# A change to a kernel

A Trainium2 kernel in raw Bass. Each change is traced through the code before it is run; then its result is given, and at the end why.

## The inputs

From the reference program:

~~~python
kernel_name = 'mk_gnn_resnorm_d2_gnn_r32_5a5948'
~~~

The reference program's inputs, by name, type and shape:

~~~text
x: float32 [3125, 32]
src: int32 [103125]
dst: int32 [103125]
edge_attr_16: float32 [103125, 16]
L0_gnn_Wf1: float32 [80, 64]
L0_gnn_bf1: float32 [64]
L0_gnn_Wf2: float32 [64, 64]
L0_gnn_bf2: float32 [64]
L0_gnn_Wn1: float32 [64, 64]
L0_gnn_bn1: float32 [64]
L0_gnn_Wn2: float32 [64, 32]
L0_gnn_bn2: float32 [32]
L1_gnn_W: float32 [64, 32]
L1_gnn_b: float32 [32]
~~~

## The kernel

This version passes the check below. Parts that the changes do not touch are left out, as marked.

~~~python
import concourse.bass as bass
from concourse import mybir
from contextlib import ExitStack
P = 128
N, F = 3125, 32
E, FE = 103125, 16
HID = 64
NB = 25
NP = NB * P
NPS = NP + P
PAD_NODE = N
TRASH = N + 1
CHUNKS = [(j, min(4, NB - j)) for j in range(0, NB, 4)]
HALVES = [(0, 12), (12, 13)]
G = 4
GS = 6
CS = G * GS
ES = CS * P
NS = -(-E // ES)
NG = NS * GS
EP = NS * ES
HW = HID + 1
SW = F + 1
R = 3
PARTS = 3
XW = PARTS * F
BY_PE = (3, 4, 5)
WIDE = len(BY_PE) * G * P
SHARED = 2
WIDE1 = WIDE - SHARED * P
HOT = 8
PIECES = {2: range(0, 5), 3: range(5, 10), 4: range(10, 15), 5: range(15, 20), 0: range(20, NB)}
EARLY = (2, 3, 4, 5)
TC = 102
EPS = 1e-5
FULLX = N // NB
ELAST = E - (NS - 1) * ES
FULLE, RESTE = ELAST // CS, ELAST % CS
# ... lines 39 to 41 left out
def build(nc, x, src, dst, ea, Wf1, bf1, Wf2, bf2, Wn1, bn1, Wn2, bn2, W, b, out):
    fp32, i32, u32 = mybir.dt.float32, mybir.dt.int32, mybir.dt.uint32
    u16, bf16 = mybir.dt.uint16, mybir.dt.bfloat16
    ALU, ACT, AX = mybir.AluOpType, mybir.ActivationFunctionType, mybir.AxisListType.X
    ds = bass.ds
    SRC, DST = 0, 1
    ctx = ExitStack()
    with ctx:
        def sb(name, shape, dt=fp32):
            return ctx.enter_context(nc.sbuf_tensor(name, shape, dt))
        def pb(name, shape):
            return ctx.enter_context(nc.psum_tensor(name, shape, fp32))
        def sem(name):
            return ctx.enter_context(nc.semaphore(name))
        ends_list = [nc.dram_tensor(f"ends_list{i}", (EP,), u16).ap() for i in range(2)]
        row_table = [nc.dram_tensor(f"row_table{i}", (NP, 2 * HID), fp32).ap() for i in range(2)]
        x1_table = nc.dram_tensor("x1_table", (NP, F), fp32).ap()
        hid_sum = [nc.dram_tensor(f"hid_sum{i}", (NPS, HW), fp32).ap() for i in range(G)]
        nei_sum = [nc.dram_tensor(f"nei_sum{i}", (NPS, SW), fp32).ap() for i in range(G)]
# ... lines 61 to 105 left out
        reach = sb("reach", [P, 4])
        flag = sb("flag", [1, 1], i32)
        ends_bc = [sb(f"ends_bc{i}", [P, 2, ES], u16) for i in range(2)]
        ea_in = [sb(f"ea_in{r}", [P, G, FE]) for r in range(R)]
# ... lines 110 to 116 left out
        def ring(at, depth, width):
            return no_hots[:, at:at + depth * G * width].rearrange("p (r c f) -> p r c f", r=depth, c=G)
# ... lines 119 to 137 left out
        def two(room, rows, at):
            return room[0:rows, at:at + 8 * P].rearrange("k (a n) -> k a n", a=2)
# ... lines 140 to 145 left out
        ps_more = pb("ps_more", [P, 512])
        ps_win = pb("ps_win", [P, 512])
        ps_src = ps_dd[DST] + [ps_more]
        ps_src1 = (ps_src, ps_pre + ps_dd[SRC][0:1])
        def hot_slot(j):
            return j % HOT if j < NB - 1 else HOT
        EA_T = 512 - P
        def x1T(windows):
            return xT if windows else nT
# ... lines 155 to 176 left out
        s_winz = sem("window_bank_zeroed")
        s_flag = sem("flag_made")
        s_ea = [sem(f"ea_landed{r}") for r in range(R)]
        s_win_in = sem("win_rows_landed")
# ... lines 181 to 240 left out
        W_DMAS = 2 * G + 2 + 1 + 1 + 2 + 3 + 2 * PARTS
        NC = len(CHUNKS)
        ENDS_AT = 3
        def plan(windows):
            mine = [g for g in range(GS) if not (windows and g in BY_PE)]
            return mine, R
        def bc_rows(side, s):
            return ends_list[side][ds(s * ES, ES)].rearrange("(a n) -> a n", a=1).to_broadcast([P, ES])
        block = ctx.enter_context(nc.Block())
        @block.sync
        def _(sp):
# ... lines 252 to 264 left out
            def write_rows(side, j0, j1):
                lo = 2 * HID * (1 - side)
                sp.dma_start(row_table[side].rearrange("(p j) f -> p j f", j=NB)[:, j0:j1, :],
                             tables[:, j0:j1, lo:lo + 2 * HID]).then_inc(s_tab[side], 16)
            def write_list(side):
                sp.wait_ge(s_endsTc, 2 * (side + 1))
                sp.dma_start(ends_list[side].rearrange("(t r p) -> r t p", r=TC, p=P), ends_T[side][:, :, :]).then_inc(s_list, 16)
# ... lines 272 to 282 left out
            sp.wait_ge(s_list, 32)
            sp.wait_ge(s_flag, 1)
            fast = sp.value_load(flag[0:1, 0:1], min_val=0, max_val=1)
            def program(windows):
                if windows:
                    sp.wait_ge(s_base, 1)
                def load_ea(n, s, g):
                    sp.wait_ge(s_T, n + 1)
                    cols = slice(g * G, (g + 1) * G)
                    if isinstance(s, int) and s == NS - 1:
                        first, rest = s * ES, min(G, RESTE - g * G)
                        sp.dma_start(ea_in[g % R][0:FULLE, :, :],
# ... lines 295 to 301 left out
                def load_window(s):
                    if windows:
                        first = sp.value_load(base_i[0:1, ds(s, 1)], min_val=0, max_val=NP - P)
                        sp.dma_start(win_rows[:, ds(s % 2, 1), :].rearrange("p a f -> p (a f)"),
                                     row_table[DST][ds(first, P), :]).then_inc(s_win_in, 16)
                def load_ends(s):
                    for side in range(2):
                        sp.dma_start(ends_bc[side][:, ds(s % 2, 1), :].rearrange("p a e -> p (a e)"),
                                     bc_rows(side, s)).then_inc(s_bc[side], 16)
                def supertile(s, first=False):
                    for g in range(GS):
                        load_ea(s * GS + g, s, g)
                        if g == 3 and not (isinstance(s, int) and s == NS - 1):
                            sp.wait_ge(s_pre, s * GS + 1)
                            sp.wait_ge(s_prep, s * GS + 1)
                            load_window(s + 1)
                            load_ends(s + 1)
                load_ends(0)
                if windows:
                    sp.wait_ge(s_tab[DST], 32)
                load_window(0)
                with sp.Fori(0, NS - 1) as s:
                    supertile(s)
                supertile(NS - 1)
                puts = NG if windows else 2 * NG
                for h, (j0, nj) in enumerate(HALVES):
                    for t in range(G):
                        sp.wait_ge(s_put[t], 16 * (1 + puts))
                        sp.dma_start(parts[:, t, j0:j0 + nj, :],
                                     hid_sum[t][0:NP, :].rearrange("(p j) f -> p j f", j=NB)[:, j0:j0 + nj, :]).then_inc(s_parts[h], 16)
                sp.wait_ge(s_x1, 1)
                sp.dma_start(x1_table.rearrange("(p j) f -> p j f", j=NB), x1[:, :, :]).then_inc(s_x1t, 16)
                again = SRC if windows else DST
                sp.wait_ge(s_n[7], NC)
                if windows:
                    sp.wait_ge(s_one, NS * NB)
                sp.dma_start(ends_bc[again][:, 0, :], bc_rows(again, 0)).then_inc(s_bc[again], 16)
                with sp.Fori(1, NS) as s:
                    if windows:
                        sp.wait_ge(s_one1, (s - 1) * NB + 1)
                    else:
                        sp.wait_ge(s_mask1, (s - 1) * GS + 1)
                    sp.dma_start(ends_bc[again][:, ds(s % 2, 1), :].rearrange("p a e -> p (a e)"), bc_rows(again, s)).then_inc(s_bc[again], 16)
                if not windows:
                    for t in range(G):
                        sp.wait_ge(s_put1[t], 16 * (1 + NG))
                        sp.dma_start(parts[:, t, :, 0:SW], nei_sum[t][0:NP, :].rearrange("(p j) f -> p j f", j=NB)).then_inc(s_parts1, 16)
                sp.wait_ge(s_x1t, 16)
                sp.wait_ge(s_y, 1)
                sp.dma_start(out.rearrange("(p j) f -> p j f", j=NB), y[0:FULLX, :, :]).then_inc(s_out, 16)
                sp.wait_ge(s_out, 16)
            with sp.If(fast == 1):
                program(True)
            with sp.Else():
                program(False)
        @block.gpsimd
        def _(pool):
            nc.gpsimd.iota(row_i[:, :], pattern=[[1, P]], base=0, channel_multiplier=0).then_inc(s_iota, 1)
            nc.gpsimd.iota(col_i[:, :], pattern=[[0, 1]], base=0, channel_multiplier=1).then_inc(s_iota, 1)
            nc.gpsimd.iota(node_i[:, :], pattern=[[1, NB]], base=0, channel_multiplier=NB).then_inc(s_iota, 1)
            pool.wait_ge(s_zero, 1)
            for t in range(G):
                pool.dma_start(hid_sum[t].rearrange("(p j) f -> p (j f)", p=P), zrow[:, 0:NPS // P * HW]).then_inc(s_put[t], 16)
            pool.wait_ge(s_tab[SRC], 32)
            for t in range(G):
                pool.wait_ge(s_put[t], 16)
            pool.wait_ge(s_flag, 1)
            fast = pool.value_load(flag[0:1, 0:1], min_val=0, max_val=1)
            def program(windows):
                sides = (SRC,) if windows else (SRC, DST)
                if not windows:
                    pool.wait_ge(s_tab[DST], 32)
                    for t in range(G):
                        pool.dma_start(nei_sum[t].rearrange("(p j) f -> p (j f)", p=P), zrow[:, 0:NPS // P * SW]).then_inc(s_put1[t], 16)
                    for t in range(G):
                        pool.wait_ge(s_put1[t], 16)
                mine, depth = plan(windows)
                k_mine = len(mine)
                def gather(m, o, columns=range(G)):
                    pool.wait_ge(s_idx, m + 1)
                    pool.nop(nofuse=True)
                    for side in sides:
                        for c in columns:
                            pool.indirect_dma_start(
                                out=got[side][:, o % depth, c, :], out_offset=None, in_=row_table[side],
                                in_offset=bass.IndirectOffsetOnAxis(ap=get_idx[side][o % depth][:, c:c + 1], axis=0))\
                                .then_inc(s_got[side][o % depth][c], 16)
                def scatter(n, g):
                    pool.wait_ge(s_sums, n + 1)
                    pool.wait_ge(s_prep, n + 1)
                    for c in range(G):
                        pool.wait_ge(s_put[c], 16 * (len(sides) * n + 1))
                    pool.nop(nofuse=True).then_inc(s_sums_free, 1)
                    for j, side in enumerate(sides):
                        for c in range(G):
                            if j:
                                pool.wait_ge(s_put[c], 16 * (len(sides) * n + 2))
                                pool.nop(nofuse=True)
                            pool.indirect_dma_start(
                                out=hid_sum[c], in_=sums[side][:, g % 2, c, :], in_offset=None,
                                out_offset=bass.IndirectOffsetOnAxis(ap=put_idx[side][g][:, c:c + 1], axis=0),
                                compute_op=ALU.add).then_inc(s_put[c], 16)
                pool.sem_inc(s_sums_free, 1)
                lead = depth - 1
                halves = (range(0, G // 2), range(G // 2, G))
                def first(gather):
                    for o in range(lead):
                        gather(o, o)
                    if windows:
                        gather(lead, lead, halves[0])
                first(gather)
                def step1(s, g):
                    last = isinstance(s, int) and s == NS - 1
                    if g == 0:
                        gather1(s * (R + 1) + R - 1, R - 1, halves[1])
                        if not (isinstance(s, int) and s == 0):
                            pool.wait_ge(s_B1, R + (s - 1) * GS + R + 1)
                        gather1(s * (R + 1) + R, R, range(SHARED))
                    elif not last:
                        o = (g - 1) // 2
                        pool.wait_ge(s_B1, R + s * GS + o + 1)
                        gather1((s + 1) * (R + 1) + o, o, halves[(g - 1) % 2])
                def step(s, g, gather, scatter):
                    if windows:
                        if g == 0:
                            gather(s * k_mine + lead, lead, halves[1])
                        elif not (isinstance(s, int) and s == NS - 1):
                            o = (g - 1) // 2
                            gather((s + 1) * k_mine + o, o, halves[(g - 1) % 2])
                    elif g in mine:
                        o = mine.index(g)
                        if not (isinstance(s, int) and o + lead >= k_mine):
                            gather(s * k_mine + o + lead, (o + lead) % k_mine)
                    if scatter:
                        scatter(s * GS + g, g)
                with pool.Fori(0, NS - 1) as s:
                    for g in range(GS):
                        step(s, g, gather, scatter)
                for g in range(GS):
                    step(NS - 1, g, gather, scatter)
                pool.wait_ge(s_x1t, 16)
                if not windows:
                    pool.sem_inc(s_sums1_free, 1)
                def gather1(m, o, columns=range(G)):
                    pool.wait_ge(s_idx1, m + 1)
                    o = o if windows else o % depth
                    pool.nop(nofuse=True)
                    for c in columns:
                        pool.indirect_dma_start(
                            out=got1[:, o, c, 0:F], out_offset=None, in_=x1_table,
                            in_offset=bass.IndirectOffsetOnAxis(ap=get_idx[SRC][o][:, c:c + 1], axis=0))\
                            .then_inc(s_got1[o][c], 16)
                def scatter1(n, g):
                    pool.wait_ge(s_sums1, n + 1 + 2)
                    pool.wait_ge(s_prep1, n + 1)
                    for c in range(G):
                        pool.wait_ge(s_put1[c], 16 * (n + 1))
                    pool.nop(nofuse=True).then_inc(s_sums1_free, 1)
                    for c in range(G):
                        pool.indirect_dma_start(
                            out=nei_sum[c], in_=sums[DST][:, g % 2, c, 0:SW], in_offset=None,
                            out_offset=bass.IndirectOffsetOnAxis(ap=put_idx[DST][g][:, c:c + 1], axis=0),
                            compute_op=ALU.add).then_inc(s_put1[c], 16)
                first(gather1)
                for g in range(GS):
                    step1(0, g) if windows else step(0, g, gather1, scatter1)
                with pool.Fori(1, NS - 1) as s:
                    for g in range(GS):
                        step1(s, g) if windows else step(s, g, gather1, scatter1)
                for g in range(GS):
                    step1(NS - 1, g) if windows else step(NS - 1, g, gather1, scatter1)
            with pool.If(fast == 1):
                program(True)
            with pool.Else():
                program(False)
        @block.scalar
        def _(act):
            def copy_xT(q):
                act.wait_ge(s_xT, q + 1)
                w = CHUNKS[q][1] * P
                nc.scalar.activation(xT[0:F, q % 2, 0:w], (ps_more, ps_win)[q % 2][0:F, 0:w], ACT.Copy).then_inc(s_xTc, 1)
            both = Wf1[0:2 * F, :].rearrange("(k r) f -> r k f", k=2)
            act.dma_start(Wends[0:F, 0:2 * HID].rearrange("r (k f) -> r k f", k=2), both).then_inc(s_we, 16)
            for k in range(2):
                act.dma_start(Wends[0:F, (2 + k) * HID:(3 + k) * HID], Wf1[F * (1 - k):F * (2 - k), :]).then_inc(s_we, 16)
            act.wait_ge(s_zero, 1)
            for k in range(2):
                act.dma_start(Wends[F:F + 1, k * HID:(k + 1) * HID], bf1.rearrange("(a n) -> a n", a=1)).then_inc(s_we, 16)
            def row(vector):
                return vector.rearrange("(a n) -> a n", a=1)
            C = Wf1[2 * F:2 * F + FE, :]
            weights = [(Wn1s[:, :], Wn1), (bn1s[:, :], bn1.rearrange("(n a) -> n a", a=1)),
                       (Wf2b[0:HID, :], Wf2), (Wf2b[HID:HW, :], row(bf2)), (Wn2b[0:HID, :], Wn2), (Wn2b[HID:HID + 1, :], row(bn2)),
                       (Wself[0:F, :], W[0:F, :]), (Wself[F:F + 1, :], row(b)), (Wnei[0:F, 0:F], W[F:2 * F, :])]
            for k in range(2):
                weights += [(Cblk[c * FE:(c + 1) * FE, c, k * HID:(k + 1) * HID], C) for c in range(G)]
                weights += [(Wsrc[t * F:(t + 1) * F, k * HID:(k + 1) * HID], Wf1[F * (1 - k):F * (2 - k), :])
                            for t in range(PARTS)]
            assert len(weights) == W_DMAS
            copy_xT(0)
            for q, (j0, nj) in enumerate(CHUNKS):
                if q + 1 < NC:
                    copy_xT(q + 1)
                for to, weight in weights[4 * q:4 * q + 4]:
                    act.dma_start(to, weight).then_inc(s_w, 16)
                if nj > 2:
                    act.wait_ge(s_rows, q + 1)
                    nc.scalar.activation(tables[:, j0 + 2:j0 + nj, :],
                                         (ps_pre[1], ps_dd[SRC][1])[q % 2][:, 0:(nj - 2) * 4 * HID]
                                         .rearrange("p (j f) -> p j f", f=4 * HID), ACT.Copy).then_inc(s_rowsa, 1)
                if q - ENDS_AT in (SRC, DST):
                    side = q - ENDS_AT
                    for h in range(2):
                        act.wait_ge(s_endsT, 2 * side + h + 1)
                        nc.scalar.activation(ends_T[side][:, 4 * h:4 * h + 4, :],
                                             ps_dd[DST][h][0:TC, :].rearrange("r (t p) -> r t p", t=4), ACT.Copy).then_inc(s_endsTc, 1)
            act.wait_ge(s_flag, 1)
            fast = act.value_load(flag[0:1, 0:1], min_val=0, max_val=1)
            def program(windows):
                sides = (SRC,) if windows else (SRC, DST)
                def copy_eaT(n, g):
                    act.wait_ge(s_T, R + n + 1)
                    nc.scalar.activation(eaT[:, g % R, :], ps_dd[SRC][(g + 1) % 2][0:G * FE, EA_T:512], ACT.Copy).then_inc(s_Tc, 1)
                mine, depth = plan(windows)
                k_mine = len(mine)
                def relu(n, s, g):
                    if g in mine:
                        act.wait_ge(s_add, s * k_mine + mine.index(g) + 1)
                        before = pre_sum[:, g % 2, :]
                    else:
                        act.wait_ge(s_pre, n + 1)
                        before = ps_pre[g % 2][:, :]
                    nc.scalar.activation(
                        hid[:, g % 2, :, :].rearrange("p c (k f) -> p c k f", k=2)[:, :, :, 0:HID],
                        before.rearrange("p (c k f) -> p c k f", c=G, k=2), ACT.Relu).then_inc(s_hid, 1)
                def copy_xs(s):
                    act.wait_ge(s_xg, HOT + (s + 1) * NB)
                    for k in range(len(BY_PE)):
                        nc.scalar.activation(xs[:, k * G * P:(k + 1) * G * P], ps_src[k][0:XW, :], ACT.Copy).then_inc(s_xgc, 1)
                def col(side, s, g, c):
                    return ends_f[side][:, :].rearrange("p (s c) -> p s c", s=NS)[:, ds(s, 1), g * G + c:g * G + c + 1].rearrange("p a c -> p (a c)")
                def equal(jobs, n, distance, made, room=0):
                    for k, (to, scalars, others) in enumerate(jobs):
                        for c in range(G):
                            last = nc.scalar.activation(apart[room + k][:, c, :], others(c), ACT.Abs, bias=scalars(c), scale=-1.0)
                        last.then_inc(distance, 1)
                    for k, (to, scalars, others) in enumerate(jobs):
                        act.wait_ge(distance, n * len(jobs) + k + 1)
                        c = 0
                        for some in to:
                            last = nc.scalar.activation(some, apart[room + k][:, c:c + some.shape[1], :], ACT.Relu, bias=ones[:, 0:1], scale=-1.0)
                            c += some.shape[1]
                    last.then_inc(made, 1)
                def job_same(side, s, g):
                    return ((same[side][:, g % R, :, :],), lambda c: col(side, s, g, c),
                            lambda c: ends_bc[side][:, ds(s % 2, 1), (g * G + c) * P:(g * G + c + 1) * P].rearrange("p a q -> p (a q)"))
                def job_window(to, s, g):
                    return (to, lambda c: local[:, ds(s, 1), g * G + c:g * G + c + 1].rearrange("p a c -> p (a c)"),
                            lambda c: row_no[:, :])
                def masks(n, s, g):
                    act.wait_ge(s_B, n + 1)
                    for side in sides:
                        act.wait_ge(s_bc[side], 16 * (s + 1))
                    jobs = [job_same(side, s, g) for side in sides]
                    if windows:
                        jobs.append(job_window((in_win[:, g % R, :, :],), s, g))
                    equal(jobs, n, s_apart, s_mask, 2 * (g % 2))
                def copy_sums(n, g):
                    act.wait_ge(s_B, R + n + 1)
                    act.wait_ge(s_sums_free, n + 1)
                    for side in sides:
                        last = nc.scalar.activation(
                            sums[side][:, g % 2, :, :],
                            ps_dd[side][g % 2][:, 0:G * HW].rearrange("p (c f) -> p c f", c=G), ACT.Copy)
                    last.then_inc(s_sums, 1)
# ... lines 577 to 581 left out
                def step(s, g):
                    n = s * GS + g
                    more = not (isinstance(s, int) and g + 2 >= GS)
                    relu(n, s, g)
                    if windows and g == BY_PE[0] - 2:
                        copy_xs(s)
                    if more:
                        masks(n + 2, s + (g + 2) // GS, (g + 2) % GS)
                    copy_sums(n, g)
                    if not (isinstance(s, int) and g + R >= GS):
                        copy_eaT(n + R, (g + R) % GS)
                with act.Fori(0, NS - 1) as s:
# ... lines 594 to 614 left out
                    act.wait_ge(s_x1W, h + 1)
                    nc.scalar.activation(x1W[:, j0:j0 + nj, :], ps_dd[SRC][h][:, 0:nj * F].rearrange("p (j f) -> p j f", j=nj),
                                         ACT.Copy).then_inc(s_x1Wc, 1)
                def masks1(n, s, g):
                    act.wait_ge(s_B1, n + 1)
                    if windows:
                        if g == BY_PE[0]:
                            to = (in_win[:, g % R, 0:SHARED, :], in_win_b[:, 0, SHARED:G, :])
                        else:
                            to = (in_win[:, g % R, :, :] if g in mine else in_win_b[:, BY_PE.index(g), :, :],)
                        equal([job_window(to, s, g)], n, s_apart1, s_mask1, g % R)
                    else:
                        act.wait_ge(s_bc[DST], 16 * (s + 1 + NS))
                        equal([job_same(DST, s, g)], n, s_apart1, s_mask1, g % R)
                def copy_sums1(n, g):
                    act.wait_ge(s_B1, R + n + 1)
                    act.wait_ge(s_sums1_free, n + 1)
                    nc.scalar.activation(
                        sums[DST][:, g % 2, :, 0:SW],
                        ps_dd[DST][g % 2][:, 0:G * SW].rearrange("p (c f) -> p c f", c=G), ACT.Copy).then_inc(s_sums1, 1)
                def copy_xg(s, parity):
                    act.wait_ge(s_xg1, HOT + (s + 1) * NB)
                    act.wait_ge(s_B1, R + s * GS + 1)
                    for k in range(len(BY_PE)):
                        n_cols = min(G, WIDE1 // P - k * G)
                        nc.scalar.activation(xg[:, k * G:k * G + n_cols, 0:XW],
                                             ps_src1[parity][k][:, 0:n_cols * XW].rearrange("p (c f) -> p c f", c=n_cols), ACT.Copy).then_inc(s_xg1c, 1)
                if not windows:
                    act.sem_inc(s_sums1, 2)
                masks1(0, 0, 0)
                masks1(1, 0, 1)
                def step1(s, parity, g):
                    n = s * GS + g
                    if windows and g == BY_PE[0] - 2:
                        copy_xg(s, parity)
                    if not windows:
                        copy_sums1(n, g)
                    if not (isinstance(s, int) and s == NS - 1 and g + 2 >= GS):
                        masks1(n + 2, s + (g + 2) // GS, (g + 2) % GS)
                    if windows and g == GS - 1:
                        act.wait_ge(s_B1, R + n + 1)
                        nc.scalar.activation(win_copy[:, :], ps_win[:, 0:SW], ACT.Copy).then_inc(s_win1c, 1)
                with act.Fori(0, NS // 2 - 1) as pair:
                    for parity in range(2):
                        for g in range(GS):
                            step1(pair * 2 + parity, parity, g)
                for s in (NS - 2, NS - 1):
                    for g in range(GS):
                        step1(s, s % 2, g)
                if not windows:
                    for q, (j0, nj) in enumerate(CHUNKS):
                        act.wait_ge(s_totalT, q + 1)
                        nc.scalar.activation(nT[:, q % 2, 0:nj * P], ps_dd[SRC][q % 2][0:SW, 0:nj * P], ACT.Copy).then_inc(s_totalTc, 1)
                act.wait_ge(s_sq, 2)
                nc.scalar.activation(stat[:, 2, :], stat[:, 1, :], ACT.Sqrt, bias=eps[:, 0:1], scale=1.0 / F).then_inc(s_sqd, 1)
            with act.If(fast == 1):
                program(True)
            with act.Else():
                program(False)
        @block.vector
        def _(dve):
            chain = [0]
            def link(ins):
                chain[0] += 1
                ins.then_inc(s_chain, 1)
                dve.wait_ge(s_chain, chain[0])
            v = nc.vector
            v.memset(ends[DST][:, NS - 1, :], PAD_NODE)
            v.memset(ends[SRC][:, NS - 1, :], PAD_NODE)
            v.memset(xn[96:P, :, :], 0.0)
            v.memset(Cblk[:, :, :], 0.0)
            v.memset(Wends[F:F + 1, :], 0.0)
            v.memset(Wnei[0:F, F:SW], 0.0)
            v.memset(Wnei[F:SW, 0:F], 0.0)
            v.memset(Wnei[F:SW, F:SW], 1.0)
            v.memset(zrow[:, :], 0.0).then_inc(s_zero, 1)
            v.memset(xT[F:F + 1, :, :], 1.0)
            v.memset(ones[:, :], 1.0)
            v.memset(eps[:, :], EPS)
            v.memset(xg[:, :, XW:XW + 1], 1.0)
            v.memset(got1[:, :, :, F:SW], 1.0)
            for k in range(2):
                v.memset(hid[:, :, :, k * HW + HID:(k + 1) * HW], 1.0)
            dve.wait_ge(s_iota, 3)
            v.tensor_copy(row_no[:, :], row_i[:, :])
            v.tensor_copy(node_no[:, :], node_i[:, :])
            link(v.tensor_copy(col_no[:, :], col_i[:, :]))
            v.tensor_scalar(trash[:, :], col_no[:, :], float(TRASH), None, ALU.add)
            v.tensor_scalar(below[:, :], row_no[:, :], col_no[:, 0:1], None, ALU.is_lt)
            v.tensor_scalar(ident[:, :], row_no[:, :], col_no[:, 0:1], None, ALU.is_equal).then_inc(s_const, 1)
            def bases():
                link(v.tensor_scalar(base[:, :], base_in[:, :], float(NP - P), None, ALU.min))
            def distances():
                link(v.tensor_tensor(local[:, :, :], ends[DST][:, :, :],
                                     base[:, :].rearrange("p (s a) -> p s a", a=1).to_broadcast([P, NS, CS]), ALU.subtract))
            def farthest():
                flat = local[:, :, :].rearrange("p s c -> p (s c)")
                v.tensor_reduce(out=reach[:, 0:1], in_=flat, axis=AX, op=ALU.max)
                link(v.tensor_reduce(out=reach[:, 1:2], in_=flat, axis=AX, op=ALU.min))
                v.tensor_scalar(reach[:, 2:3], reach[:, 0:1], P - 0.5, None, ALU.is_gt)
                link(v.tensor_scalar(reach[:, 1:2], reach[:, 1:2], -0.5, None, ALU.is_lt))
                v.tensor_tensor(reach[:, 3:4], reach[:, 1:2], reach[:, 2:3], ALU.add).then_inc(s_reach, 1)
            def floats():
                dve.wait_ge(s_ends, 16 * 8)
                for side in range(2):
                    v.tensor_copy(ends_f[side][:, :], ends[side][:, :, :].rearrange("p s c -> p (s c)")).then_inc(s_endsf, 1)
            between = {1: floats, 2: bases, 3: distances, 4: farthest}
            for q, (j0, nj) in enumerate(CHUNKS):
                dve.wait_ge(s_rows, q + 1)
                w = min(nj, 2)
                v.tensor_copy(tables[:, j0:j0 + w, :], (ps_pre[0], ps_dd[SRC][0])[q % 2][:, 0:w * 4 * HID]
                              .rearrange("p (j f) -> p j f", f=4 * HID)).then_inc(s_rowsd, 1)
                if q in between:
                    between[q]()
            dve.wait_ge(s_far, 1)
            v.tensor_scalar(flag[:, :], ps_win[0:1, 0:1], 0.5, None, ALU.is_lt).then_inc(s_flag, 1)
            v.tensor_copy(base_i[:, :], base[:, :]).then_inc(s_base, 1)
            v.memset(base_before[:, 0:1], 0)
            v.tensor_copy(base_before[:, 1:NS + 1], base[:, :])
            v.tensor_scalar(base_p[:, :], base[:, :], col_no[:, 0:1], None, ALU.add)
            v.memset(hid_win_sum[:, :], 0.0)
            for side in range(2):
                v.tensor_scalar(trash_shift[side][:, :, :], ends[side][:, :, :], -1.0, trash[:, 0:1], ALU.mult, ALU.add)
            def split(whole, part, over, after):
                after(v.tensor_copy(part[0], whole))
                after(v.tensor_tensor(over, whole, part[0], ALU.subtract))
                after(v.tensor_copy(part[1], over))
                return v.tensor_tensor(part[2], over, part[1], ALU.subtract)
            def split_x(whole):
                return split(whole[:, :, :], [xparts[:, :, t * F:(t + 1) * F] for t in range(PARTS)], centred[:, :, :], link)
            split_x(xn).then_inc(s_xp, 1)
            dve.wait_ge(s_flag, 1)
            fast = dve.value_load(flag[0:1, 0:1], min_val=0, max_val=1)
            before = chain[0]
            def program(windows):
                chain[0] = before
                sides = (SRC,) if windows else (SRC, DST)
                mine, depth = plan(windows)
                k_mine = len(mine)
                def copy_idx(s, o, which, signal):
                    for side in which:
                        last = v.tensor_copy(get_idx[side][o % depth][:, :], col(side, s, mine[o]))
                    last.then_inc(signal, 1)
                def col(side, s, g):
                    return ends[side][:, ds(s, 1), g * G:(g + 1) * G].rearrange("p a c -> p (a c)")
                def bcast(side, s, g):
                    return ends_bc[side][:, ds(s % 2, 1), g * G * P:(g + 1) * G * P].rearrange("p a (c q) -> p (a c) q", q=P)
                def rows(small):
                    return small.rearrange("p (a q) -> p a q", a=1).to_broadcast([P, G, P])
                def cols(array, s, g):
                    return array[:, ds(s, 1), g * G:(g + 1) * G].rearrange("p a c -> p (a c)")
                def dedup(side, s, g, after):
                    after(v.tensor_tensor(earlier[:, :, :], same[side][:, g % R, :, :], rows(below[:, :]), ALU.mult))
                    after(v.tensor_reduce(out=dup[:, :], in_=earlier[:, :, :], axis=AX, op=ALU.max))
                    after(v.tensor_tensor(shift[:, :], cols(trash_shift[side], s, g), dup[:, :], ALU.mult))
                    return v.tensor_tensor(put_idx[side][g][:, :], shift[:, :], col(side, s, g), ALU.add)
                LINKS = 3 * len(sides)
                def prep(n, s, g):
                    count = [0]
                    def after(ins):
                        count[0] += 1
                        ins.then_inc(s_link, 1)
                        dve.wait_ge(s_link, n * LINKS + count[0])
                    dve.wait_ge(s_mask, n + 1)
                    for side in sides:
                        last = dedup(side, s, g, after)
                    last.then_inc(s_prep, 1)
                def window_T(n, s, g):
                    if windows:
                        dve.wait_ge(s_bc[DST], 16 * (s + 1))
                        dve.wait_ge(s_B, n + 1)
                        v.tensor_scalar(in_winT[:, g % R, :, :], bcast(DST, s, g), base_p[:, ds(s, 1)], None,
                                        ALU.is_equal).then_inc(s_winT, 1)
                def add(n, s, g):
                    o = mine.index(g)
                    dve.wait_ge(s_pre, n + 1)
                    for side in sides:
                        for c in range(G):
                            dve.wait_ge(s_got[side][o % depth][c], 16 * (s * (k_mine // depth) + o // depth + 1))
                    acc = pre_sum[:, g % 2, :]
                    ins = v.tensor_tensor(acc, ps_pre[g % 2][:, :],
                                          got[SRC][:, o % depth, :, :].rearrange("p c f -> p (c f)"), ALU.add)
                    if not windows:
                        ins.then_inc(s_a, 1)
                        dve.wait_ge(s_a, n + 1)
                        ins = v.tensor_tensor(acc, acc, got[DST][:, o % depth, :, :].rearrange("p c f -> p (c f)"), ALU.add)
                    ins.then_inc(s_add, 1)
                def flush(s, whole, width, at, ready, need, signal):
                    first = dve.value_load(base_before[0:1, ds(s, 1)], min_val=0, max_val=NP - P)
                    dve.wait_ge(ready, need)
                    v.tensor_tensor(whole[0:width, ds(first, P)], whole[0:width, ds(first, P)],
                                    ps_win[0:width, at:at + P], ALU.add).then_inc(signal, 1)
                def one_hots(s, piece, again, used, made):
                    wide = WIDE1 if again else WIDE
                    if piece[0] == 0:
                        dve.wait_ge(s_bc[SRC], 16 * (s + 1 + again))
                    for j in piece:
                        dve.wait_ge(used, s * NB + j + 1)
                        v.tensor_scalar(one_of[:, hot_slot(j), 0:wide],
                                        ends_bc[SRC][:, ds(s % 2, 1), ES - wide:ES].rearrange("p a e -> p (a e)"),
                                        node_no[:, j:j + 1], None, ALU.is_equal).then_inc(made, 1)
                def ahead(s, g, again, used, made):
                    if windows and g in PIECES and not (isinstance(s, int) and g in EARLY):
                        one_hots(s + 1 if g in EARLY else s, PIECES[g], again, used, made)
                def next_idx(s, g, which, signal):
                    o = mine.index(g) + depth
                    if o < k_mine:
                        copy_idx(s, o, which, signal)
                    elif not (isinstance(s, int) and s == NS - 1):
                        copy_idx(s + 1, o - k_mine, which, signal)
                def split_window(s):
                    count = [0]
                    def after(ins):
                        count[0] += 1
                        ins.then_inc(s_split, 1)
                        dve.wait_ge(s_split, s * 3 + count[0])
                    dve.wait_ge(s_win_in, 16 * (s + 1))
                    at = ds(s % 2, 1)
                    split(win_rows[:, at, :].rearrange("p a f -> p (a f)"),
                          [win_parts[:, at, t, :].rearrange("p a f -> p (a f)") for t in range(PARTS)],
                          rest[:, :], after).then_inc(s_winp, 1)
                for o in range(depth):
                    copy_idx(0, o, sides, s_idx)
                window_T(0, 0, 0)
                prep(0, 0, 0)
                if windows:
                    v.memset(ps_win[:, :], 0.0).then_inc(s_winz, 1)
                    split_window(0)
                    for g in EARLY:
                        one_hots(0, PIECES[g], 0, s_xg, s_one)
                    dve.wait_ge(s_w, 16 * W_DMAS)
                    split(Wsrc[:, :], [Wsrc_parts[:, t, :] for t in range(PARTS)], rest[0:XW, :], link).then_inc(s_Wp, 1)
                def step(s, g):
                    n = s * GS + g
                    more = not (isinstance(s, int) and n == NG - 1)
                    if more:
                        window_T(n + 1, s + (g + 1) // GS, (g + 1) % GS)
# ... lines 852 to 858 left out
                    ahead(s, g, 0, s_xg, s_one)
                    if windows and g == 1 and not (isinstance(s, int) and s == NS - 1):
                        split_window(s + 1)
                if windows:
# ... lines 863 to 871 left out
                def add_tables(q):
                    j0, nj = CHUNKS[q]
                    table = [parts[:, t, j0:j0 + nj, :] for t in range(G)]
                    dve.wait_ge(s_parts[j0 >= HALVES[1][0]], 16 * G)
                    v.tensor_tensor(table[0], table[0], table[1], ALU.add)
                    link(v.tensor_tensor(table[2], table[2], table[3], ALU.add))
                    v.tensor_tensor(table[0], table[0], table[2], ALU.add).then_inc(s_psum, 1)
                add_tables(0)
                hid_cols = hid_win_sum[:, :].rearrange("f (p j) -> f j p", j=NB)
                for t in range(NC + 3):
# ... lines 882 to 889 left out
                    if t >= 3:
                        j0, nj = CHUNKS[t - 3]
                        dve.wait_ge(s_n[6], t - 2)
                        v.tensor_tensor(y[:, j0:j0 + nj, :], xn[:, j0:j0 + nj, :],
                                        (ps_more, ps_win)[(t - 3) % 2][:, 0:nj * F].rearrange("p (j f) -> p j f", j=nj),
                                        ALU.add).then_inc(s_n[7], 1)
                def layer_norm(dest, source, turn):
                    y2 = squares
                    def across(small):
                        return small.rearrange("p (j a) -> p j a", a=1).to_broadcast([P, NB, F])
                    link(v.tensor_reduce(out=stat[:, 0, :], in_=source[:, :, :], axis=AX, op=ALU.add))
                    link(v.tensor_scalar(stat[:, 0, :], stat[:, 0, :], 1.0 / F, None, ALU.mult))
                    link(v.tensor_tensor(centred[:, :, :], source[:, :, :], across(stat[:, 0, :]), ALU.subtract))
                    link(v.tensor_tensor(y2[:, :, :], centred[:, :, :], centred[:, :, :], ALU.mult))
                    v.tensor_reduce(out=stat[:, 1, :], in_=y2[:, :, :], axis=AX, op=ALU.add).then_inc(s_sq, 1)
                    dve.wait_ge(s_sqd, turn)
                    link(v.reciprocal(stat[:, 3, :], stat[:, 2, :]))
                    return v.tensor_tensor(dest[:, :, :], centred[:, :, :], across(stat[:, 3, :]), ALU.mult)
# ... lines 908 to 914 left out
                def prep1(n, s, g):
                    count = [0]
                    def after(ins):
                        count[0] += 1
                        ins.then_inc(s_link1, 1)
                        dve.wait_ge(s_link1, n * 3 + count[0])
                    if not windows:
                        dve.wait_ge(s_mask1, n + 1)
                        dedup(DST, s, g, after).then_inc(s_prep1, 1)
                def copy_idx1(s, o):
                    v.tensor_copy(get_idx[SRC][o][:, :], col(SRC, s, o)).then_inc(s_idx1, 1)
# ... lines 926 to 932 left out
                def step1(s, g):
                    n = s * GS + g
                    if g + 1 < GS:
                        prep1(n + 1, s, g + 1)
                    elif not (isinstance(s, int) and s == NS - 1):
                        prep1(n + 1, s + 1, 0)
                    if windows and 1 <= g <= R + 1:
                        for c in range(SHARED if g == R + 1 else G):
                            dve.wait_ge(s_got1[g - 1][c], 16 * (s + 1))
                        if not (isinstance(s, int) and s == NS - 1):
                            copy_idx1(s + 1, g - 1)
                    ahead(s, g, NS, s_xg1, s_one1)
# ... lines 945 to 962 left out
                for h, (j0, nj) in enumerate(HALVES):
                    dve.wait_ge(s_nei, h + 1)
                    at = slice(j0, j0 + nj)
                    made = ps_pre[h][:, 0:nj * SW].rearrange("p (j f) -> p j f", j=nj)
                    link(v.tensor_scalar(stat[:, 0:1, at].rearrange("p a j -> p j a"), made[:, :, F:SW], 1.0, None, ALU.max))
                    link(v.reciprocal(stat[:, 1, at], stat[:, 0, at]))
                    link(v.tensor_tensor(y[:, at, :], made[:, :, 0:F],
# ... lines 970 to 979 left out
        def _(pe):
            pe.wait_ge(s_const, 1)
            pe.wait_ge(s_x, 16)
            def x_T(q):
                j0, nj = CHUNKS[q]
                for j in range(nj):
                    last = nc.tensor.transpose((ps_more, ps_win)[q % 2][0:F, j * P:(j + 1) * P], xn[:, j0 + j, :], ident[:, :])
                last.then_inc(s_xT, 1)
            def turn_ends(side):
                pe.wait_ge(s_endsf, side + 1)
                for h in range(2):
                    if side:
                        pe.wait_ge(s_endsTc, h + 1)
                    for t in range(4):
                        first = (4 * h + t) * TC
                        last = nc.tensor.transpose(ps_dd[DST][h][0:TC, t * P:(t + 1) * P], ends_f[side][:, first:first + TC], ident[:, :])
                    last.then_inc(s_endsT, 1)
# ... lines 997 to 1012 left out
            pe.wait_ge(s_reach, 1)
            nc.tensor.matmul(ps_win[0:1, 0:1], reach[:, 3:4], ones[:, 0:1], start=True, stop=True).then_inc(s_far, 1)
            pe.wait_ge(s_rowsd, NC)
            pe.wait_ge(s_rowsa, NC - 1)
            pe.wait_ge(s_flag, 1)
            fast = pe.value_load(flag[0:1, 0:1], min_val=0, max_val=1)
            def program(windows):
                sides = (SRC,) if windows else (SRC, DST)
# ... lines 1021 to 1023 left out
                def ea_T(n, s, g):
                    loads = s * (GS // R) + g // R + 1
                    if isinstance(s, int) and s == NS - 1:
                        loads += g // R + 1
                    pe.wait_ge(s_ea[g % R], 16 * loads)
                    pe.nop(nofuse=True)
                    nc.tensor.transpose(
                        ps_dd[SRC][(g + 1) % 2][0:G * FE, EA_T:512],
                        ea_in[g % R][:, :, :].rearrange("p c f -> p (c f)"), ident[:, :]).then_inc(s_T, 1)
# ... lines 1033 to 1056 left out
                def ahead(s, g, made, used, product):
                    if windows and g in PIECES and not (isinstance(s, int) and s == NS - 1 and g in EARLY):
                        for j in PIECES[g]:
                            pe.wait_ge(made, (s + 1 if g in EARLY else s) * NB + j + 1)
                            product(j).then_inc(used, 1)
                def columns(j):
                    for k in range(len(BY_PE)):
                        last = nc.tensor.matmul(ps_src[k][0:XW, :], xparts[:, j, :], one_of[:, hot_slot(j), k * G * P:(k + 1) * G * P],
                                                start=j == 0, stop=j == NB - 1)
                    return last
                def rows(j, banks):
                    columns = WIDE1 // P
                    for c in range(columns):
                        last = nc.tensor.matmul(banks[c // G][:, c % G * XW:(c % G + 1) * XW], one_of[:, hot_slot(j), c * P:(c + 1) * P],
                                                xparts[:, j, :], start=j == 0 and c % G == 0,
                                                stop=j == NB - 1 and (c % G == G - 1 or c == columns - 1))
                    return last
                def use(n, s, g):
                    pe.wait_ge(s_hid, n + 1)
                    if g + R < GS:
                        ea_T(n + R, s, g + R)
                    elif not (isinstance(s, int) and s == NS - 1):
                        ea_T(n + R, s + 1, g + R - GS)
                    pe.wait_ge(s_mask, n + 1)
                    if windows:
                        if g == 0:
                            pe.wait_ge(s_win_free, s + 1)
                        for c in range(G):
                            nc.tensor.matmul(ps_win[0:HW, 0:P], hid[:, g % 2, c, 0:HW], in_win[:, g % R, c, :],
                                             start=g == 0 and c == 0, stop=g == GS - 1 and c == G - 1)
                    for side in sides:
# ... lines 1088 to 1092 left out
                def turn(s):
                    pe.wait_ge(s_win1c, s + 1)
                    pe.nop(nofuse=True)
                    nc.tensor.transpose(ps_win[0:SW, P:2 * P], win_copy[:, :], ident[:, :]).then_inc(s_win1n, 1)
                pe.wait_ge(s_w, 16 * W_DMAS)
                if windows:
# ... lines 1099 to 1110 left out
                def step(s, g):
                    n = s * GS + g
                    end = isinstance(s, int) and s == NS - 1
                    if g + 1 < GS:
                        pre(n + 1, s, g + 1)
                    elif not end:
                        pre(n + 1, s + 1, 0)
                    use(n, s, g)
                    if windows and PIECES.get(g, (1,))[0] == 0:
                        pe.wait_ge(s_xgc, (s + 1) * len(BY_PE))
                    ahead(s, g, s_one, s_xg, columns)
# ... lines 1122 to 1127 left out
                for t in range(NC + 3):
# ... lines 1129 to 1144 left out
                    if t >= 3:
# ... lines 1146 to 1149 left out
                        for j in range(CHUNKS[q][1]):
                            last = nc.tensor.matmul((ps_more, ps_win)[q % 2][:, j * F:(j + 1) * F], uT[:, q % 2, j * P:(j + 1) * P],
                                                    Wn2b[:, :], start=True, stop=True)
                        last.then_inc(s_n[6], 1)
                pe.wait_ge(s_x1, 1)
                def x1_T(q):
                    j0, nj = CHUNKS[q]
                    for j in range(nj):
                        last = nc.tensor.transpose(ps_pre[q % 2][0:F, j * P:(j + 1) * P], x1[:, j0 + j, :], ident[:, :])
                    last.then_inc(s_x1T, 1)
                x1_T(0)
                for q, (j0, nj) in enumerate(CHUNKS):
# ... lines 1162 to 1164 left out
                    for j in range(j0, j0 + nj):
                        h = int(j >= HALVES[1][0])
                        at = (j - HALVES[h][0]) * F
                        last = nc.tensor.matmul(ps_dd[SRC][h][:, at:at + F], x1T(windows)[:, q % 2, (j - j0) * P:(j - j0 + 1) * P],
# ... lines 1169 to 1171 left out
                def use1(n, s, g):
# ... lines 1173 to 1184 left out
                    for c in range(by_pool):
                        if windows:
                            last = nc.tensor.matmul(ps_win[:, 0:SW], in_win[:, g % R, c, :], got1[:, slot, c, :],
                                                    start=g == 0 and c == 0, stop=False)
                        else:
                            last = nc.tensor.matmul(ps_dd[DST][g % 2][:, c * SW:(c + 1) * SW], same[DST][:, g % R, c, :],
                                                    got1[:, slot, c, :], start=True, stop=True)
                    if by_pool < G:
                        k = BY_PE.index(g)
                        pe.wait_ge(s_xg1c, s * len(BY_PE) + k + 1)
                        for c in range(by_pool, G):
                            for t in range(PARTS):
                                width = SW if t == PARTS - 1 else F
                                last = nc.tensor.matmul(ps_win[:, 0:width], in_win_b[:, k, c, :], xg[:, k * G + c - SHARED, t * F:t * F + width],
                                                        start=False, stop=g == GS - 1 and c == G - 1 and t == PARTS - 1)
                    last.then_inc(s_B1, 1)
# ... lines 1201 to 1207 left out
                def step1(s, parity, g):
                    if not windows:
                        pe.wait_ge(s_sums1, s * GS + g + 1)
                    if windows and g == 0:
                        turn(s)
                    banks = ps_src1[(parity + (g in EARLY)) % 2]
                    ahead(s, g, s_one1, s_xg1, lambda j: rows(j, banks))
                    use1(s * GS + g, s, g)
# ... lines 1216 to 1222 left out
                def products(j0, nj, columns):
                    for j in range(j0, j0 + nj):
                        h = int(j >= HALVES[1][0])
                        at = (j - HALVES[h][0]) * SW
                        last = nc.tensor.matmul(ps_pre[h][:, at:at + SW], columns(j), Wnei[:, :], start=True, stop=True)
                    if j0 + nj in (HALVES[1][0], NB):
                        last.then_inc(s_nei, 1)
# ... lines 1230 to 1237 left out
                    def total_T(q):
                        j0, nj = CHUNKS[q]
                        for j in range(nj):
                            last = nc.tensor.transpose(ps_dd[SRC][q % 2][0:SW, j * P:(j + 1) * P], total[:, j0 + j, :], ident[:, :])
                        last.then_inc(s_totalT, 1)
# ... lines 1243 to 1252 left out
_INS = ['x', 'src', 'dst', 'edge_attr_16', 'L0_gnn_Wf1', 'L0_gnn_bf1', 'L0_gnn_Wf2', 'L0_gnn_bf2', 'L0_gnn_Wn1',
        'L0_gnn_bn1', 'L0_gnn_Wn2', 'L0_gnn_bn2', 'L1_gnn_W', 'L1_gnn_b']
_OUTS = [((N, F), 'float32')]
def kernel(**inputs):
# ... lines 1257 to 1262 left out
    for name in _INS:
        a = _np.ascontiguousarray(inputs[name])
        arrays[f"in_{name}_dram"] = a
        args.append(nc.dram_tensor(f"in_{name}_dram", a.shape, _mybir.dt.from_np(a.dtype), kind="ExternalInput").ap())
    for i, (shape, dtype) in enumerate(_OUTS):
        dt = _mybir.dt.from_np(_np.dtype(dtype))
        args.append(nc.dram_tensor(f"out_{i}_dram", shape, dt, kind="ExternalOutput").ap())
# ... lines 1270 to 1274 left out
~~~

## The check

Each version is built for the chip and then run in the instruction-level simulator with its race detector on. The run must end, and the outputs must be finite and agree with the reference within bounds. A version can fail by a data race, a semaphore race, a deadlock, NaN or inf, wrong values, a read of memory that it has not written, or a refusal by the build. The simulator fills memory that was never written with NaN and refuses most reads of bytes that still belong to an earlier tile.

## Change 1, to the kernel above

~~~diff
--- before.py
+++ after.py
@@ -727,7 +727,7 @@
                 if q in between:
                     between[q]()
             dve.wait_ge(s_far, 1)
-            v.tensor_scalar(flag[:, :], ps_win[0:1, 0:1], 0.5, None, ALU.is_lt).then_inc(s_flag, 1)
+            v.tensor_scalar(flag[:, :], ps_win[0:1, 0:1], -1.0, None, ALU.is_lt).then_inc(s_flag, 1)
             v.tensor_copy(base_i[:, :], base[:, :]).then_inc(s_base, 1)
             v.memset(base_before[:, 0:1], 0)
             v.tensor_copy(base_before[:, 1:NS + 1], base[:, :])
~~~

### Trace

1. There is one hunk, in the vector engine's flag line. The scalar operand of `is_lt` goes from 0.5 to -1.0. It reads `ps_win[0:1, 0:1]`, writes `flag` (i32, [1,1]) and increments `s_flag` once, as before. No buffer, bank, shape or count changes.

2. Legality: the input is one PSUM element, the output is SBUF, and the scalar is still an immediate. `dve.wait_ge(s_far, 1)` still precedes the read. This closes.

3. What value does `flag` take? `ps_win[0,0]` comes from `matmul(ps_win[0:1, 0:1], reach[:, 3:4], ones[:, 0:1], ...)`, the sum over 128 partitions of `reach[:,3]`. That column is the sum of an `is_gt` and an `is_lt` result, each 0 or 1. The sum lies in 0..256, so `< -1.0` is never true and `flag` is always 0. All engines read the same flag and branch on `fast == 1`, so all run `program(False)`. There is no split between engines.

4. The fallback is a full program, so the question is whether it is right. With `windows` false, `plan` gives `mine = [0..5]`, depth 3, `k_mine = 6`, `lead = 2`. NS = ceil(103125/3072) = 34 and NG = 204.

5. Layer one gathers: `first(gather)` issues m = 0, 1. In `Fori(0, NS - 1)` `s` is a register, so the guard `not (isinstance(s, int) and o + lead >= k_mine)` is true for every g. Trip 0 issues m = 2..7, and trip 32 issues 194..199. The last, integer `step(33)` issues 200..203 and skips 204, 205. All 204 gathers are issued.

6. Layer one scatters: does the second side upset `s_put`? It starts at 16, `scatter(n)` waits for 16*(2n+1), then 16*(2n+2), and the end is 16*409. SP waits for 16*(1+2*204) = 16*409. `s_sums_free` starts at 1 and reaches n+2 at scatter n, after scatter n-1 has landed, so the two `sums` slots are safe. This closes.

7. `ends_bc` in layer two: `again` is DST, and `masks1` waits for 16*(s+1+34). Layer one supplied 34 loads per side, so the count matches. SP loads s into slot s%2 after `s_mask1 >= (s-1)*GS+1`, when the masks of s-2 are done. This closes.

8. Layer two scatter counts: `act.sem_inc(s_sums1, 2)` matches `scatter1`'s `n + 1 + 2`. `s_put1` starts at 16 from zeroing `nei_sum`, and SP waits for 16*(1+NG). This closes if 204 scatters run.

9. Layer two gathers: is the loop split as in layer one? It is not. `first(gather1)` issues m = 0, 1; then `step(0, g, gather1, scatter1)` runs with the Python integer 0; then come `Fori(1, NS - 1)` and `step(NS - 1, ...)`. With s = 0, g = 0..3 issue m = 2, 3, 4, 5. At g = 4, o + lead = 6, and at g = 5 it is 7. Because `isinstance(0, int)` holds, the guard, which treats any integer s as the last, skips both. Gathers m = 6 and 7 are never issued.

10. Does anything else issue them? At register s = 1, g = 0 the call is `gather1(6 + 0 + 2, 2)`, so m = 8. Nothing returns to 6 or 7. Slot 0 of `got1` has seen m = 0 and 3, so each `s_got1[0][c]` stands at 32, while edge group n = 6 needs the third arrival, 48.

11. Follow the stop. After m = 8, whose index wait is fed from left-out vector lines, pool enters `scatter1(6, 0)` and waits for `s_sums1 >= 9`. The start of 2 plus copies 0..5 gives 8. The ninth comes from `copy_sums1(6)`, behind `s_B1 >= R + 7`, which is `use1(6)`, reading `got1` slot 0. `use1`'s got wait is left out. With a wait on arrivals, PE stalls on m = 6, and pool cannot pass `scatter1(6)` to issue m = 9, the next gather into slot 0. The engines wait in a circle.

12. Forecast: the branch is legal and layer one balances. The layer two peel drops two gathers on every schedule, so a hang at supertile 1 is expected. A lesser alternative is stale rows giving wrong values, should the unseen wait not count arrivals. The windows path never met this guard, because it calls `step1` there.

Verdict before the run: it deadlocks (chance of passing: 4 in 100).

### Result

The version deadlocked.

~~~text
DeadlockException: Deadlock detected!
simulate(): machine quiescent with 5 timeline(s) still parked — deadlock:
  Core 0: PL waits for ACT, ACT waits for PE, PE waits for PL.
  The program has branches, so an instruction said to be still to come may never run.
  Core 0: PL is stuck at I-2148 (RegisterAlu, just after kernel.py:450): l1_sums_ready (Sem228) is 8 and must be >= 9. ACT I-4718 (Activation, kernel.py:632) adds 1 on each pass of its loop, and ACT is stuck in that loop at I-4958; 23 more instructions would add to it.
  Core 0: ACT is stuck at I-4958 (RegisterAlu, just before kernel.py:632): l1_rows_used (Sem227) is 9 and must be >= 10. PE I-10833 (Matmult, kernel.py:1190) adds 1 on each pass of its loop, and PE is stuck in that loop at I-10914; 23 more instructions would add to it.
  Core 0: PE is stuck at I-10914 (EventSemaphore, just before kernel.py:1190): l1_got_0_0 (Sem209) is 32 and must be >= 48. PL I-2175 (DMACopy, kernel.py:450) would add 16, but comes 15 instructions after I-2148, where PL is stuck; 2 more instructions would add to it.
  Core 0: SP is stuck at I-11206 (FusedRegOps, just before kernel.py:344): l1_masks_made (Sem170) is 8 and must be >= 13. ACT I-4758 (Activation, kernel.py:552) adds 1 on each pass of its loop, and ACT is stuck in that loop at I-4958; 21 more instructions would add to it.
  ... the rest is left out
~~~

## Trying a fix

Step 9 found it: the guard in `step` takes integer s = 0 for the last supertile. PE's `l1_got_0_0` at 32 against 48 is missing gather m = 6; ACT's 9 against 10 and PL's 8 against 9 follow from it. The guard must also test `s == NS - 1`.

~~~diff
--- before.py
+++ after.py
@@ -431,5 +431,5 @@
                     elif g in mine:
                         o = mine.index(g)
-                        if not (isinstance(s, int) and o + lead >= k_mine):
+                        if not (isinstance(s, int) and s == NS - 1 and o + lead >= k_mine):
                             gather(s * k_mine + o + lead, (o + lead) % k_mine)
                     if scatter:
~~~

Supertile 0 now issues m = 6 and 7, so layer two issues all 204 gathers, while supertile 33 still skips 204 and 205. Gather 6 follows `scatter1(3)`, whose `s_sums1` wait covers `use1(3)`, so slot 0 of `got1` is free. Layer one is unchanged. The remaining risk lies in the left-out index and arrival waits, and in any later fault of the fallback that the hang hid; the printed counts close, so a pass is likely. Chance of passing: 87 in 100.

The patched version passed the check.

The pass confirms that with `s == NS - 1` in the guard the forced path runs to its end with right values; the patched version was not run on a chip. The patch cures the fault: supertile 0 issues gathers 6 and 7, and no wait is added. It gives up no overlap and leaves the -1.0 threshold as it was. The forecast left the index and arrival waits open because those lines are left out; the run raised no fault there.

## Why change 1 failed

The rule is that a guard for the last trip must test the trip number wherever another trip is peeled too. `isinstance(s, int)` shows only that the trip is unrolled, which matches the last trip only where no other trip is peeled. Layer one peels one supertile, layer two peels the first as well. Before the change the flag selected the windows path, where layer two calls `step1`, so the fallback, where the guard sees integer 0, was not run.

A chip would likely hang too (not run): by the code these are ordinary semaphore waits in a circle, and the Trainium skill's page "Debugging Trainium Hangs" lists unsatisfiable waits as a cause.

The trace in hindsight. The forecast of a hang was right. Step 9 decided it, and the counts in steps 10 and 11 recur in the message.

Step 11 rested on PE's got wait, which is left out; the message confirms it. That also settles step 12's "stale rows giving wrong values", which does not arise here. Step 3's reading that the flag is always 0 is borne out by the parked second-layer waits (named `l1_`) being those of the path without windows.

SP, needing 13 masks and having 8, is a follower: step 7's `(s-1)*GS+1` gives 13 at s = 3. The pass of the patched version bears out the layer two balance in steps 7 and 8, once all 204 gathers are issued.

To carry over. When a change forces a branch that the test inputs did not take, trace that branch's peeled loop trips: a guard that uses `isinstance(s, int)` to mean the last trip also fires on a peeled first trip, so count its gathers against the waits.
